# A change to a kernel

A Trainium2 kernel in raw Bass. Each change is traced through the code before it is run; then its result is given, and at the end why.

## The inputs

From the reference program:

~~~python
kernel_name = 'mk_dlrm_tower_d1_rec_r8_786a94'
~~~

The reference program's inputs, by name, type and shape:

~~~text
dense_ctx: float32 [2048, 16]
ids: int32 [2048, 27]
tbl_0: float32 [12500, 128]
tbl_1: float32 [12500, 128]
tbl_2: float32 [125000, 128]
tbl_3: float32 [12500, 128]
tbl_4: float32 [1000, 128]
tbl_5: float32 [1250, 128]
tbl_6: float32 [1250, 128]
tbl_7: float32 [12500, 128]
tbl_8: float32 [1250, 128]
tbl_9: float32 [12500, 128]
tbl_10: float32 [1250, 128]
tbl_11: float32 [1250, 128]
tbl_12: float32 [12500, 128]
tbl_13: float32 [1000, 128]
tbl_14: float32 [1250, 128]
tbl_15: float32 [12500, 128]
tbl_16: float32 [1250, 128]
tbl_17: float32 [12500, 128]
tbl_18: float32 [1000, 128]
tbl_19: float32 [1000, 128]
tbl_20: float32 [1250, 128]
tbl_21: float32 [1000, 128]
tbl_22: float32 [1000, 128]
tbl_23: float32 [1000, 128]
tbl_24: float32 [1250, 128]
tbl_25: float32 [1250, 128]
tbl_26: float32 [1250, 128]
W_top1: float32 [367, 512]
b_top1: float32 [512]
W_top2: float32 [512, 256]
b_top2: float32 [256]
W_top3: float32 [256, 1]
~~~

## The kernel

This version passes the check below.

~~~python
from contextlib import ExitStack
import concourse.bass as bass
from concourse import mybir
P = 128
F32 = mybir.dt.float32
F32R = mybir.dt.float32r
I32 = mybir.dt.int32
ONE_HOT = (4, 13, 18, 19, 21, 22, 23)
ROWS_PER_CHUNK = 125
DIRECT = 6
def feature_order(feats):
    return [f for f in range(feats) if f not in ONE_HOT] + list(ONE_HOT)
def input_order(feats, dense):
    order = feature_order(feats)
    rows = []
    for some in (range(DIRECT, feats), range(1, DIRECT)):
        for n in some:
            for m in range(n):
                a, b = sorted((order[m], order[n]))
                rows.append(b * (b - 1) // 2 + a)
    return rows + list(range(len(rows), len(rows) + dense))
ALU = mybir.AluOpType
ACT = mybir.ActivationFunctionType
def dlrm_tower(nc, dense, ids, idsT, tables, w1, b1, w2, b2, w3, y):
    B, FEATS = ids.shape
    D = tables[0].shape[1]
    DENSE = dense.shape[1]
    H1, H2 = w2.shape
    FLAT = w1.shape[0]
    PAIRS = FEATS * (FEATS - 1) // 2
    assert D == P and FLAT == PAIRS + DENSE
    TILE = P
    TT = 4
    BLOCK = TILE * TT
    BLOCKS = B // BLOCK
    ROWS = 32
    J = P // ROWS
    G = BLOCK // J
    GT = TILE // J
    N = FEATS - DIRECT
    XP = DIRECT * (DIRECT - 1) // 2
    MAIN = PAIRS - XP
    X_AT = P - ROWS
    PER_BANK = 4
    GATHERED = [f for f in range(FEATS) if f not in ONE_HOT]
    GF = len(GATHERED)
    QUADS = -(-GF // PER_BANK)
    HALF = BLOCK // 2
    HT = HALF // TILE
    O = len(ONE_HOT)
    R = ROWS_PER_CHUNK
    CHUNKS = [tables[f].shape[0] // R for f in ONE_HOT]
    MAXC = max(CHUNKS)
    GROUP = 2
    GROUPS = [c // GROUP for c in CHUNKS]
    GROUP_AT = [sum(GROUPS[:o]) for o in range(O + 1)]
    GH = GROUP_AT[O]
    SLOTS = 4
    ID_SLOTS = O
    STEPS = O + HT * QUADS
    STAGES = 4
    assert all(tables[f].shape[0] == R * c and c % GROUP == 0 for f, c in zip(ONE_HOT, CHUNKS))
    assert 2 * GH % SLOTS == 0
    UNIT = PER_BANK
    UNITS = GT // UNIT
    GRAM_BANKS = 3
    ZB = -(-N // PER_BANK)
    KC = -(-MAIN // P)
    MAIN_ROWS = [min(P, MAIN - k * P) for k in range(KC)]
    K_ROWS = MAIN_ROWS[:-1] + [X_AT + XP + DENSE]
    assert MAIN_ROWS[-1] <= X_AT and XP + DENSE <= ROWS and MAIN_ROWS[-1] >= X_AT - ROWS
    C1 = H1 // P
    C2 = H2 // P
    def quad(q):
        return range(q * PER_BANK, min(GF, (q + 1) * PER_BANK))
    X_QUADS = -(-DIRECT // PER_BANK)
    X_PAIRS = [(m, n) for n in range(1, DIRECT) for m in range(n)]
    PRODUCTS = 3
    assert XP % PRODUCTS == 0 and C2 <= KC - 1
    EMBT_BANKS = 3
    def tile_plan(t):
        mine = range(-(-O * t // HT), -(-O * (t + 1) // HT))
        plan = []
        for i, o in enumerate(mine):
            share = range(QUADS * i // len(mine), QUADS * (i + 1) // len(mine))
            plan += [("quad", t, q) for q in share] + [("one_hot", o)]
        return plan
    plans = [tile_plan(t) for t in range(HT)]
    last_plans = [[step for step in plan if step[0] == "quad"] for plan in plans]
    PREPARED = 3
    assert sum(map(len, plans)) == STEPS and O > PREPARED and O % ID_SLOTS == 0
    def same_bank(at, steps_before):
        if at >= EMBT_BANKS:
            return EMBT_BANKS
        return at + steps_before - max(k for k in range(steps_before) if k % EMBT_BANKS == at)
    BACK = [same_bank(at, 2 * STEPS) for at in range(EMBT_BANKS + 1)]
    assert BACK == [same_bank(at, O) for at in range(EMBT_BANKS + 1)]
    ctx = ExitStack()
    with ctx:
        def sb(name, shape, dt=F32):
            return ctx.enter_context(nc.sbuf_tensor(name, shape, dt))
        def ps(name, shape):
            return ctx.enter_context(nc.psum_tensor(name, shape, F32))
        def sem(name):
            return ctx.enter_context(nc.semaphore(name))
        idx = sb("idx", [P, TT, FEATS], I32)
        extra = sb("extra", [P, TT, XP + DENSE])
        products = sb("products", [P, PRODUCTS, D])
        emb = sb("emb", [P, 2, GF, D])
        tbl_space = sb("tbl_space", [P, 2, sum(CHUNKS), D], F32R)
        ids_rows = sb("ids_rows", [R, ID_SLOTS, HALF], I32)
        one_hot = sb("one_hot", [R, SLOTS, GROUP, HALF], F32R)
        row_i = sb("row_i", [R, 1], I32)
        minus_row = sb("minus_row", [R, 1])
        embT = sb("embT", [P, TT, TILE, ROWS])
        gram = sb("gram", [P, N, G])
        flatT = sb("flatT", [P, KC, BLOCK])
        h1T = sb("h1T", [P, C1, BLOCK])
        y_sb = sb("y_sb", [1, BLOCK])
        w1_sb = sb("w1_sb", [P, KC, H1])
        w2_sb = sb("w2_sb", [P, C1, H2])
        w3_sb = sb("w3_sb", [P, C2])
        b1_sb = sb("b1_sb", [P, C1])
        b2_sb = sb("b2_sb", [P, C2])
        ident = sb("ident", [P, P])
        flat = h1T[:, :, :].rearrange("p c n -> p (c n)")[:, 0:J * MAIN].rearrange("p (j k) -> p j k", j=J)
        h2T = flatT
        tbl_parts = tbl_space[0:R, :, :, :]
        space = tbl_space[:, :, :, :].rearrange("p a c d -> p (a c d)")
        sizes = [KC * H1, C1 * H2, KC * BLOCK, C1 * BLOCK]
        assert 2 * sum(sizes) <= 2 * sum(CHUNKS) * D
        w1_parts, w2_parts, x_parts, h1_parts = (
            space[:, 2 * sum(sizes[:i]):2 * sum(sizes[:i + 1])].rearrange("p (a k n) -> p a k n", a=2, k=k)
            for i, k in enumerate((KC, C1, KC, C1)))
        embT_feats = embT[:, :, :, :].rearrange("p t c f -> p t f c")
        gram_flat = gram[0:R, :, :].rearrange("p n g -> p (n g)")
        stage = [gram_flat[:, 0:MAXC * D], gram_flat[:, MAXC * D:2 * MAXC * D],
                 h1T[0:R, :, :].rearrange("p c n -> p (c n)")[:, 0:MAXC * D],
                 flatT[0:R, :, :].rearrange("p c n -> p (c n)")[:, 0:MAXC * D]]
        part_at = [sum(CHUNKS[:o]) for o in range(O)]
        embT_ps = [ps(f"embT_ps{i}", [P, 512]) for i in range(EMBT_BANKS)]
        gram_ps = [ps(f"gram_ps{i}", [P, 512]) for i in range(GRAM_BANKS)]
        late_ps = [ps(f"late_ps{i}", [P, 512]) for i in range(2)]
        end_z_ps = embT_ps + gram_ps
        end_flat_ps = [late_ps[1], late_ps[0], embT_ps[0]]
        end_h1_ps = gram_ps + [embT_ps[1]]
        end_h2_ps = [embT_ps[2], late_ps[1]]
        end_y_ps = late_ps[0]
        assert ZB <= len(end_z_ps) and KC <= len(end_flat_ps) and C1 <= len(end_h1_ps) and C2 <= len(end_h2_ps)
        END_Z_OF_ACT = (1, 4)
        WHOLE = [(slice(0, P), slice(0, KC - 1)), (slice(0, K_ROWS[-1]), slice(KC - 1, KC))]
        ident_zeroed = sem("ident_zeroed")
        ident_ready = sem("ident_ready")
        pad_zeroed = sem("pad_zeroed")
        weights_loaded = sem("weights_loaded")
        idx_loaded = [sem(f"idx_loaded{t}") for t in range(TT)]
        gathered = [[sem(f"gathered{b}_{q}") for q in range(QUADS)] for b in range(2)]
        gather_allowed = sem("gather_allowed")
        turned = sem("turned")
        row_dotted = sem("row_dotted")
        w1_gap_zeroed = sem("w1_gap_zeroed")
        flatT_gap_zeroed = sem("flatT_gap_zeroed")
        extra_turned = sem("extra_turned")
        extra_ready = sem("extra_ready")
        rows_numbered = sem("rows_numbered")
        minus_row_ready = sem("minus_row_ready")
        ids_relative = sem("ids_relative")
        staged = [sem(f"staged{i}") for i in range(STAGES)]
        high_ready = sem("high_ready")
        low_ready = sem("low_ready")
        ids_loaded = [sem(f"ids_loaded{i}") for i in range(ID_SLOTS)]
        one_hot_built = sem("one_hot_built")
        one_hot_used = sem("one_hot_used")
        embT_ready = sem("embT_ready")
        dotted = sem("dotted")
        gram_ready = sem("gram_ready")
        z_turned = sem("z_turned")
        flat_ready = sem("flat_ready")
        dense_loaded = sem("dense_loaded")
        flat_turned = sem("flat_turned")
        flatT_ready = sem("flatT_ready")
        h1_summed = sem("h1_summed")
        h1_ready = sem("h1_ready")
        h2_summed = sem("h2_summed")
        h2_ready = sem("h2_ready")
        y_summed = sem("y_summed")
        y_ready = sem("y_ready")
        y_stored = sem("y_stored")
        weights_high = sem("weights_high")
        weights_low = sem("weights_low")
        extra_high = sem("extra_high")
        act_flat_ready = sem("act_flat_ready")
        x_high = sem("x_high")
        x_low = sem("x_low")
        h1_high = sem("h1_high")
        h1_whole = sem("h1_whole")
        h1_low = sem("h1_low")
        block = ctx.enter_context(nc.Block())
        def each_block(eng, body):
            body(0)
            with eng.Fori(1, BLOCKS - 1) as s:
                body(s)
            body(BLOCKS - 1)
        def last(s):
            return isinstance(s, int) and s == BLOCKS - 1
        def alone(s, half):
            return last(s) and half == 1
        def steps(s, half, t):
            mine = last_plans if alone(s, half) else plans
            first_at = STEPS * half + sum(len(plan) for plan in mine[:t])
            for at, step in enumerate(mine[t], first_at):
                before = O + 2 * STEPS * s + at
                yield step[0], step[1:], at % EMBT_BANKS, before, before + 1 - BACK[min(at, EMBT_BANKS)]
        def copied(s, half, t):
            return [before for kind, _, _, before, _ in steps(s, half, t) if kind == "quad"][-1] + 1
        def z_after(o):
            return range(min(ZB, max(0, 2 * o - 1)), min(ZB, 2 * o + 1))
        def dots_to_flat(copy, bank, z):
            for i, n in enumerate(range(DIRECT + z * PER_BANK, DIRECT + min(N, (z + 1) * PER_BANK))):
                at = n * (n - 1) // 2 - XP
                done = copy(flat[:, :, at:at + n],
                            bank[:, i * P:(i + 1) * P].rearrange("p (j m) -> p j m", j=J)[:, :, 0:n])
            return done
        def to_order(rows):
            return rows.rearrange("r (j t g) -> r t g j", j=J, t=TT)
        def from_samples(rows):
            return rows.rearrange("r (t g j) -> r t g j", j=J, t=TT)
        def following(s, half):
            return (s, 1) if half == 0 else (s + 1, 0)
        def first(s):
            return isinstance(s, int) and s == 0
        @block.sync
        def _(sp):
            def load_idx(s, t):
                if not first(s):
                    sp.wait_ge(turned, QUADS * (TT * (s - 1) + t + 1))
                sp.dma_start(idx[:, t, :], ids[bass.ds(s * BLOCK + t * TILE, TILE), :]).then_inc(idx_loaded[t], 16)
            def load_ids(s, half, some):
                for o in some:
                    f = ONE_HOT[o]
                    if not (first(s) and half == 0 and o < ID_SLOTS):
                        sp.wait_ge(one_hot_built, GH * (2 * s + half - (o < ID_SLOTS)) +
                                   GROUP_AT[(o - ID_SLOTS) % O + 1])
                    src = idsT[f:f + 1, bass.ds(s * BLOCK + half * HALF, HALF)].to_broadcast([R, HALF])
                    sp.dma_start(ids_rows[:, o % ID_SLOTS, :], src).then_inc(ids_loaded[o % ID_SLOTS], 16)
            def load_dense(s):
                if not first(s):
                    sp.wait_ge(extra_turned, s)
                src = dense[bass.ds(s * BLOCK, BLOCK), :].rearrange("(t p) f -> p t f", t=TT)
                sp.dma_start(extra[:, :, XP:XP + DENSE], src).then_inc(dense_loaded, 16)
            load_idx(0, 0)
            load_ids(0, 0, range(ID_SLOTS))
            for t in range(1, TT):
                load_idx(0, t)
            load_ids(0, 0, range(ID_SLOTS, O))
            sp.wait_ge(w1_gap_zeroed, 1)
            for k in range(KC):
                sp.dma_start(w1_sb[0:MAIN_ROWS[k], k, :], w1[k * P:k * P + MAIN_ROWS[k], :]).then_inc(weights_loaded, 16)
            sp.dma_start(w1_sb[X_AT:X_AT + XP + DENSE, KC - 1, :], w1[MAIN:FLAT, :]).then_inc(weights_loaded, 16)
            sp.dma_start(w2_sb[:, :, :], w2.rearrange("(k p) n -> p k n", p=P)).then_inc(weights_loaded, 16)
            sp.dma_start(w3_sb[:, :], w3).then_inc(weights_loaded, 16)
            sp.dma_start(b1_sb[:, :], b1).then_inc(weights_loaded, 16)
            sp.dma_start(b2_sb[:, :], b2).then_inc(weights_loaded, 16)
            load_dense(0)
            load_ids(0, 1, range(O))
            with sp.Fori(1, BLOCKS) as s:
                for half in range(2):
                    load_ids(s, half, range(PREPARED))
                    for t in range(half * HT, (half + 1) * HT):
                        load_idx(s, t)
                    if half == 1:
                        load_dense(s)
                    load_ids(s, half, range(PREPARED, O))
        @block.gpsimd
        def _(pool):
            pool.memset(ident[:, :], 0.0).then_inc(ident_zeroed, 1)
            pool.wait_ge(ident_zeroed, 1)
            pool.affine_select(out=ident[:, :], in_=ident[:, :], compare_op=ALU.not_equal, fill=1.0, base=0,
                               pattern=[[-1, P]], channel_multiplier=1).then_inc(ident_ready, 1)
            pool.iota(row_i[:, :], pattern=[[0, 1]], base=0, channel_multiplier=-1).then_inc(rows_numbered, 1)
            def gathers(s):
                for t in range(TT):
                    pool.wait_ge(idx_loaded[t], 16 * (s + 1))
                    for q in range(QUADS):
                        if not (first(s) and t < 2):
                            pool.wait_ge(turned, QUADS * (TT * s + t - 2) + q + 1)
                            if q < X_QUADS:
                                pool.wait_ge(row_dotted, XP * (TT * s + t - 1))
                        pool.sem_inc(gather_allowed, 1)
                        for f in quad(q):
                            pool.indirect_dma_start(
                                emb[:, t % 2, f, :], None, tables[GATHERED[f]][:, :],
                                bass.IndirectOffsetOnAxis(ap=idx[:, t, GATHERED[f]:GATHERED[f] + 1], axis=0),
                            ).then_inc(gathered[t % 2][q], 16)
            each_block(pool, gathers)
        @block.tensor
        def _(pe):
            pe.wait_ge(ident_ready, 1)
            pe.wait_ge(pad_zeroed, TT)
            def bank_free(done):
                if not (isinstance(done, int) and done <= 0):
                    pe.wait_ge(embT_ready, done)
            def read_one_hot(s, half, o, bank, done):
                bank_free(done)
                if first(s) and half == 0:
                    pe.wait_ge(low_ready, o + 1)
                for i in range(GROUPS[o]):
                    k = GROUP_AT[o] + i
                    pe.wait_ge(one_hot_built, GH * (2 * s + half) + k + 1)
                    for c in range(GROUP):
                        chunk = i * GROUP + c
                        for part in range(2):
                            mm = pe.matmul(embT_ps[bank][:, 0:HALF], tbl_parts[:, part, part_at[o] + chunk, :],
                                           one_hot[:, (half * GH + k) % SLOTS, c, :],
                                           start=(chunk == 0 and part == 0),
                                           stop=(chunk == CHUNKS[o] - 1 and part == 1))
                    mm.then_inc(one_hot_used, 1)
            def turn(s, t, q, bank, done):
                pe.wait_ge(gathered[t % 2][q], 16 * len(quad(q)) * (2 * s + t // 2 + 1))
                bank_free(done)
                for i in range(len(quad(q))):
                    mm = pe.transpose(embT_ps[bank][:, i * P:(i + 1) * P], emb[:, t % 2, q * PER_BANK + i, :],
                                      ident[:, :])
                mm.then_inc(turned, 1)
            def dots(s, t):
                for u in range(UNITS):
                    same = u - GRAM_BANKS if u >= GRAM_BANKS else (UNITS - 1 - u) // GRAM_BANKS * GRAM_BANKS + u - UNITS
                    if not (first(s) and t == 0 and same < 0):
                        pe.wait_ge(gram_ready, UNITS * (TT * s + t) + same + 1)
                    for i in range(UNIT):
                        c = (u * UNIT + i) * J
                        o = gram_ps[u % GRAM_BANKS][:, i * J * N:(i + 1) * J * N]
                        mm = pe.matmul(o, embT[:, t, c:c + J, :], embT[:, t, c:c + J, DIRECT:FEATS],
                                         start=True, stop=True)
                    mm.then_inc(dotted, 1)
            def turn_extra(s):
                pe.wait_ge(row_dotted, XP * TT * (s + 1))
                pe.wait_ge(dense_loaded, 16 * (s + 1))
                if not first(s):
                    pe.wait_ge(*(h2_ready, C2 * s) if last(s) else (h1_ready, C1 * s))
                for t in range(TT):
                    mm = pe.transpose(late_ps[1][0:XP + DENSE, t * P:(t + 1) * P], extra[:, t, :], ident[:, :])
                mm.then_inc(extra_turned, 1)
            def turn_dots(s, z):
                if z == 0:
                    pe.wait_ge(gram_ready, UNITS * TT * (s + 1))
                    pe.wait_ge(extra_ready, s + 1)
                    if not first(s):
                        pe.wait_ge(y_ready, s)
                elif z >= 2:
                    pe.wait_ge(flat_ready, ZB * s + z - 1)
                for i, n in enumerate(range(z * PER_BANK, min(N, (z + 1) * PER_BANK))):
                    mm = pe.transpose(late_ps[(1 + z) % 2][:, i * P:(i + 1) * P], gram[:, n, :], ident[:, :])
                mm.then_inc(z_turned, 1)
            def turn_flat(s):
                pe.wait_ge(flat_ready, ZB * (s + 1))
                for k in range(KC):
                    if k >= 2:
                        pe.wait_ge(flatT_ready, KC * s + k - 1)
                    for j in range(J):
                        mm = pe.transpose(late_ps[(1 + ZB + k) % 2][0:MAIN_ROWS[k], j * P:(j + 1) * P],
                                          flat[:, j, k * P:k * P + MAIN_ROWS[k]], ident[:, :])
                    mm.then_inc(flat_turned, 1)
            def layer1(s):
                pe.wait_ge(flatT_ready, KC * (s + 1))
                pe.wait_ge(extra_ready, s + 1)
                pe.wait_ge(flatT_gap_zeroed, 1)
                for c in range(C1):
                    if c >= 2:
                        pe.wait_ge(h1_ready, C1 * s + c - 1)
                    for k in range(KC):
                        rows = K_ROWS[k]
                        mm = pe.matmul(late_ps[(1 + ZB + KC + c) % 2][:, :], w1_sb[0:rows, k, c * P:(c + 1) * P],
                                       flatT[0:rows, k, :], start=(k == 0), stop=(k == KC - 1))
                    mm.then_inc(h1_summed, 1)
            def layer2(s, after_extra):
                pe.wait_ge(h1_ready, C1 * (s + 1))
                for c in range(C2):
                    if c == 1 and after_extra:
                        pe.wait_ge(extra_ready, s + 2)
                    for k in range(C1):
                        mm = pe.matmul(late_ps[(1 + ZB + KC + C1 + c) % 2][:, :], w2_sb[:, k, c * P:(c + 1) * P],
                                         h1T[:, k, :], start=(k == 0), stop=(k == C1 - 1))
                    mm.then_inc(h2_summed, 1)
            def layer3(s):
                pe.wait_ge(h2_ready, C2 * (s + 1))
                for k in range(C2):
                    mm = pe.matmul(late_ps[(1 + ZB + KC + C1 + C2) % 2][0:1, :], w3_sb[:, k:k + 1], h2T[:, k, :],
                                     start=(k == 0), stop=(k == C2 - 1))
                mm.then_inc(y_summed, 1)
            def split_products(out, lhs, rhs, cols, rows, high_waits, low_wait):
                n = len(rows)
                terms = [(0, 0, k) for k in range(n)] + [(1, 0, k) for k in range(n)] + [(0, 1, k) for k in range(n)]
                for i, (a, b, k) in enumerate(terms):
                    if i < n and high_waits:
                        pe.wait_ge(*high_waits[k])
                    if i == 2 * n and low_wait:
                        pe.wait_ge(*low_wait)
                    mm = pe.matmul(out[:, :], lhs[0:rows[k], a, k, cols], rhs[0:rows[k], b, k, :],
                                   start=(i == 0), stop=(i == len(terms) - 1))
                return mm
            def end():
                s = BLOCKS - 1
                pe.wait_ge(gram_ready, UNITS * TT * BLOCKS)
                for z in range(ZB):
                    for i, n in enumerate(range(z * PER_BANK, min(N, (z + 1) * PER_BANK))):
                        mm = pe.transpose(end_z_ps[z][:, i * P:(i + 1) * P], gram[:, n, :], ident[:, :])
                    mm.then_inc(z_turned, 1)
                pe.wait_ge(flat_ready, ZB * BLOCKS - len(END_Z_OF_ACT))
                pe.wait_ge(act_flat_ready, len(END_Z_OF_ACT))
                pe.wait_ge(extra_ready, BLOCKS)
                pe.wait_ge(y_ready, s)
                for k in range(KC):
                    for j in range(J):
                        mm = pe.transpose(end_flat_ps[k][0:MAIN_ROWS[k], j * P:(j + 1) * P],
                                          flat[:, j, k * P:k * P + MAIN_ROWS[k]], ident[:, :])
                    mm.then_inc(flat_turned, 1)
                pe.wait_ge(weights_low, len(WHOLE) + 1)
                for c in range(C1):
                    split_products(end_h1_ps[c], w1_parts, x_parts, slice(c * P, (c + 1) * P), K_ROWS,
                                   c == 0 and [(x_high, k + 1) for k in range(KC)],
                                   c == 0 and (x_low, KC)).then_inc(h1_summed, 1)
                for c in range(C2):
                    split_products(end_h2_ps[c], w2_parts, h1_parts, slice(c * P, (c + 1) * P), [P] * C1,
                                   c == 0 and [(h1_high, k + 1) for k in range(C1)],
                                   c == 0 and (h1_low, C1)).then_inc(h2_summed, 1)
                for k in range(C2):
                    pe.wait_ge(h2_ready, C2 * s + k + 1)
                    mm = pe.matmul(end_y_ps[0:1, :], w3_sb[:, k:k + 1], h2T[:, k, :],
                                   start=(k == 0), stop=(k == C2 - 1))
                mm.then_inc(y_summed, 1)
            def tile(s, half, t):
                for kind, what, bank, _, done in steps(s, half, t):
                    if kind == "quad":
                        turn(s, half * HT + what[0], what[1], bank, done)
                        continue
                    o = what[0]
                    read_one_hot(*following(s, half), o, bank, done)
                    if half == 0 and not first(s):
                        for z in z_after(o):
                            turn_dots(s - 1, z)
                        if o == O - 2:
                            turn_flat(s - 1)
                if half == 0 and t == 1 and not first(s):
                    layer1(s - 1)
                if half == 1 and t == 1:
                    turn_extra(s)
                    if not first(s) and not last(s):
                        layer2(s - 1, True)
                pe.wait_ge(embT_ready, copied(s, half, t))
                dots(s, half * HT + t)
                if alone(s, half) and t == 0:
                    layer2(s - 1, False)
            def body(s):
                for half in range(2):
                    for t in range(HT):
                        tile(s, half, t)
                if first(s):
                    pe.wait_ge(weights_loaded, 16 * (KC + 5))
                else:
                    layer3(s - 1)
            for o in range(O):
                read_one_hot(0, 0, o, o % EMBT_BANKS, o - EMBT_BANKS + 1)
            each_block(pe, body)
            end()
        @block.vector
        def _(dve):
            dve.memset(w1_sb[X_AT - ROWS:X_AT, KC - 1, :], 0.0).then_inc(w1_gap_zeroed, 1)
            for t in range(TT):
                dve.memset(embT[:, t, :, FEATS:ROWS], 0.0).then_inc(pad_zeroed, 1)
            def split_low(o):
                at = slice(part_at[o], part_at[o] + CHUNKS[o])
                raw = stage[o % STAGES][:, 0:CHUNKS[o] * D].rearrange("p (c d) -> p c d", d=D)
                dve.wait_ge(high_ready, o + 1)
                dve.tensor_tensor(tbl_parts[:, 1, at, :], raw, tbl_parts[:, 0, at, :].bitcast(F32),
                                  ALU.subtract).then_inc(low_ready, 1)
            def build(s, half, o):
                dve.wait_ge(ids_relative, O * (2 * s + half) + o + 1)
                for i in range(GROUPS[o]):
                    k = GROUP_AT[o] + i
                    if not (first(s) and half == 0 and k < SLOTS):
                        dve.wait_ge(one_hot_used, GH * (2 * s + half) + k - SLOTS + 1)
                    for c in range(GROUP):
                        chunk = i * GROUP + c
                        done = dve.tensor_scalar(one_hot[:, (half * GH + k) % SLOTS, c, :],
                                                 ids_rows[:, o % ID_SLOTS, :].bitcast(F32),
                                                 float(R * chunk), None, ALU.is_equal)
                    done.then_inc(one_hot_built, 1)
            def copy_dots(s, z):
                if z == 0 and not first(s):
                    dve.wait_ge(h2_summed, C2 * s)
                dve.wait_ge(z_turned, ZB * s + z + 1)
                done = dots_to_flat(dve.tensor_copy, late_ps[(1 + z) % 2], z)
                done.then_inc(flat_ready, 1)
            def dot_rows(s, t):
                for q in range(X_QUADS):
                    dve.wait_ge(gathered[t % 2][q], 16 * len(quad(q)) * (2 * s + t // 2 + 1))
                if t == 0 and not first(s):
                    dve.wait_ge(extra_turned, s)
                for i, (m, n) in enumerate(X_PAIRS):
                    if not (first(s) and t == 0 and i < PRODUCTS):
                        dve.wait_ge(row_dotted, XP * (TT * s + t) + i - PRODUCTS + 1)
                    dve.tensor_tensor_reduce(
                        out=products[:, i % PRODUCTS, :], in0=emb[:, t % 2, m, :], in1=emb[:, t % 2, n, :],
                        scale=1.0, scalar=0.0, op0=ALU.mult, op1=ALU.add,
                        accum_out=extra[:, t, i:i + 1]).then_inc(row_dotted, 1)
            def tile(s, half, t):
                for kind, what, _, _, _ in steps(s, half, t):
                    if kind == "one_hot":
                        o = what[0]
                        build(*following(s, half), o)
                        if half == 0 and not first(s) and o >= 1:
                            for z in z_after(o - 1):
                                copy_dots(s - 1, z)
                    if kind == "quad" and what[1] == X_QUADS - 1:
                        dot_rows(s, half * HT + t)
            def body(s):
                for half in range(2):
                    for t in range(HT):
                        tile(s, half, t)
            def low(part, whole, high, done):
                dve.tensor_tensor(part, whole, high.bitcast(F32), ALU.subtract).then_inc(done, 1)
            def end():
                for i, (rows, ks) in enumerate(WHOLE):
                    dve.wait_ge(weights_high, i + 1)
                    low(w1_parts[rows, 1, ks, :], w1_sb[rows, ks, :], w1_parts[rows, 0, ks, :], weights_low)
                dve.wait_ge(weights_high, len(WHOLE) + 1)
                low(w2_parts[:, 1, :, :], w2_sb[:, :, :], w2_parts[:, 0, :, :], weights_low)
                dve.wait_ge(extra_high, 1)
                low(to_order(x_parts[X_AT:K_ROWS[-1], 1, KC - 1, :]), from_samples(late_ps[1][0:XP + DENSE, :]),
                    to_order(x_parts[X_AT:K_ROWS[-1], 0, KC - 1, :]), extra_ready)
                dve.wait_ge(h2_summed, C2 * (BLOCKS - 1))
                for z in range(ZB):
                    if z not in END_Z_OF_ACT:
                        dve.wait_ge(z_turned, ZB * (BLOCKS - 1) + z + 1)
                        dots_to_flat(dve.tensor_copy, end_z_ps[z], z).then_inc(flat_ready, 1)
                for k in range(KC):
                    dve.wait_ge(x_high, k + 1)
                    rows = slice(0, MAIN_ROWS[k])
                    low(x_parts[rows, 1, k, :], end_flat_ps[k][rows, :], x_parts[rows, 0, k, :], x_low)
                for c in range(C1):
                    dve.wait_ge(h1_whole, c + 1)
                    low(h1_parts[:, 1, c, :], h1T[:, c, :], h1_parts[:, 0, c, :], h1_low)
            for o in range(O):
                if o == 0:
                    build(0, 0, o)
                split_low(o)
                if o > 0:
                    build(0, 0, o)
            dve.memset(flatT[X_AT - ROWS:X_AT, KC - 1, :], 0.0).then_inc(flatT_gap_zeroed, 1)
            each_block(dve, body)
            end()
        @block.scalar
        def _(act):
            SPLIT_AHEAD = 2
            def load_table(o):
                f = ONE_HOT[o]
                act.dma_start(stage[o % STAGES][:, 0:CHUNKS[o] * D].rearrange("p (c d) -> p c d", d=D),
                              tables[f].rearrange("(c p) d -> p c d", p=R)).then_inc(staged[o % STAGES], 16)
            def split_high(o):
                raw = stage[o % STAGES][:, 0:CHUNKS[o] * D].rearrange("p (c d) -> p c d", d=D)
                act.wait_ge(staged[o % STAGES], 16 * (o // STAGES + 1))
                act.copy(tbl_parts[:, 0, part_at[o]:part_at[o] + CHUNKS[o], :], raw).then_inc(high_ready, 1)
            def prepare(s, half, o):
                act.wait_ge(ids_loaded[o % ID_SLOTS], 16 * (O // ID_SLOTS * (2 * s + half) + o // ID_SLOTS + 1))
                ids_of = ids_rows[:, o % ID_SLOTS, :]
                act.activation(ids_of.bitcast(F32), ids_of, ACT.Identity, bias=minus_row[:, :]).then_inc(ids_relative, 1)
            def prepare_after(s, half, o):
                if o + PREPARED < O:
                    prepare(s, half, o + PREPARED)
                elif not alone(s, half):
                    prepare(*following(s, half), o + PREPARED - O)
            def copy_one_hot(s, half, o, bank):
                act.wait_ge(one_hot_used, GH * (2 * s + half) + GROUP_AT[o + 1])
                act.copy(embT_feats[:, half * HT:(half + 1) * HT, GF + o, :],
                         embT_ps[bank][:, 0:HALF].rearrange("p (t c) -> p t c", t=HT)).then_inc(embT_ready, 1)
            def copy_turned(s, t, q, bank):
                n = len(quad(q))
                act.wait_ge(turned, QUADS * (TT * s + t) + q + 1)
                act.copy(embT_feats[:, t, quad(q)[0]:quad(q)[0] + n, :],
                         embT_ps[bank][:, 0:n * P].rearrange("p (f c) -> p f c", f=n)).then_inc(embT_ready, 1)
            def copy_gram(s, t):
                if t == 0 and not first(s):
                    act.wait_ge(z_turned, ZB * s)
                for u in range(UNITS):
                    act.wait_ge(dotted, UNITS * (TT * s + t) + u + 1)
                    g = t * GT + u * UNIT
                    for j in range(J):
                        rows = slice(j * ROWS, (j + 1) * ROWS)
                        src = gram_ps[u % GRAM_BANKS][rows, 0:UNIT * J * N].rearrange(
                            "p (g j n) -> p g j n", g=UNIT, j=J)[:, :, j, :]
                        dst = gram[rows, :, g:g + UNIT].rearrange("p n g -> p g n")
                        done = act.copy(dst, src)
                    done.then_inc(gram_ready, 1)
            def copy_extra(s):
                act.wait_ge(extra_turned, s + 1)
                if last(s):
                    act.copy(to_order(x_parts[X_AT:K_ROWS[-1], 0, KC - 1, :]),
                             from_samples(late_ps[1][0:XP + DENSE, :])).then_inc(extra_high, 1)
                else:
                    act.copy(to_order(flatT[X_AT:K_ROWS[-1], KC - 1, :]),
                             from_samples(late_ps[1][0:XP + DENSE, :])).then_inc(extra_ready, 1)
            def copy_flat(s):
                for k in range(KC):
                    act.wait_ge(flat_turned, KC * s + k + 1)
                    if k == KC - 1:
                        act.wait_ge(flatT_gap_zeroed, 1)
                    act.copy(flatT[0:MAIN_ROWS[k], k, :],
                             late_ps[(1 + ZB + k) % 2][0:MAIN_ROWS[k], :]).then_inc(flatT_ready, 1)
            def relu1(s):
                for c in range(C1):
                    act.wait_ge(h1_summed, C1 * s + c + 1)
                    act.activation(h1T[:, c, :], late_ps[(1 + ZB + KC + c) % 2][:, :], ACT.Relu,
                                   bias=b1_sb[:, c:c + 1]).then_inc(h1_ready, 1)
            def relu2(s):
                for c in range(C2):
                    act.wait_ge(h2_summed, C2 * s + c + 1)
                    act.activation(h2T[:, c, :], late_ps[(1 + ZB + KC + C1 + c) % 2][:, :], ACT.Relu,
                                   bias=b2_sb[:, c:c + 1]).then_inc(h2_ready, 1)
            def split_weights():
                for rows, ks in WHOLE:
                    act.copy(w1_parts[rows, 0, ks, :], w1_sb[rows, ks, :]).then_inc(weights_high, 1)
                act.copy(w2_parts[:, 0, :, :], w2_sb[:, :, :]).then_inc(weights_high, 1)
                for part in range(2):
                    gap = slice(X_AT - ROWS, X_AT)
                    act.copy(x_parts[gap, part, KC - 1, :], flatT[gap, KC - 1, :])
            def end():
                s = BLOCKS - 1
                act.wait_ge(h2_summed, C2 * s)
                for z in END_Z_OF_ACT:
                    act.wait_ge(z_turned, ZB * s + z + 1)
                    dots_to_flat(act.copy, end_z_ps[z], z).then_inc(act_flat_ready, 1)
                for k in range(KC):
                    act.wait_ge(flat_turned, KC * s + k + 1)
                    rows = slice(0, MAIN_ROWS[k])
                    act.copy(x_parts[rows, 0, k, :], end_flat_ps[k][rows, :]).then_inc(x_high, 1)
                for c in range(C1):
                    act.wait_ge(h1_summed, C1 * s + c + 1)
                    act.activation(h1_parts[:, 0, c, :], end_h1_ps[c][:, :], ACT.Relu,
                                   bias=b1_sb[:, c:c + 1]).then_inc(h1_high, 1)
                    act.activation(h1T[:, c, :], end_h1_ps[c][:, :], ACT.Relu,
                                   bias=b1_sb[:, c:c + 1]).then_inc(h1_whole, 1)
                for c in range(C2):
                    act.wait_ge(h2_summed, C2 * s + c + 1)
                    act.activation(h2T[:, c, :], end_h2_ps[c][:, :], ACT.Relu,
                                   bias=b2_sb[:, c:c + 1]).then_inc(h2_ready, 1)
                store(s, end_y_ps)
            def store(s, bank):
                act.wait_ge(y_summed, s + 1)
                if not first(s):
                    act.wait_ge(y_stored, 16 * s)
                act.copy(y_sb[0:1, :].rearrange("a (g j) -> a j g", j=J),
                         bank[0:1, :].rearrange("a (j g) -> a j g", j=J),
                         ).then_inc(y_ready, 1)
                act.wait_ge(y_ready, s + 1)
                act.dma_start(y[bass.ds(s * BLOCK, BLOCK), :].rearrange("n a -> a n"),
                              y_sb[0:1, :]).then_inc(y_stored, 16)
            def tile(s, half, t):
                for kind, what, bank, _, _ in steps(s, half, t):
                    if kind == "quad":
                        copy_turned(s, half * HT + what[0], what[1], bank)
                        continue
                    o = what[0]
                    copy_one_hot(*following(s, half), o, bank)
                    prepare_after(*following(s, half), o)
                    if half == 0 and not first(s) and o == O - 2:
                        copy_flat(s - 1)
                if half == 0 and t == 1 and not first(s):
                    relu1(s - 1)
                if half == 1 and t == 1:
                    copy_extra(s)
                    if not first(s) and not last(s):
                        relu2(s - 1)
                copy_gram(s, half * HT + t)
                if alone(s, half) and t == 0:
                    split_weights()
                    relu2(s - 1)
            def body(s):
                for half in range(2):
                    if not (first(s) and half == 0):
                        act.wait_ge(dotted, UNITS * HT * (2 * s + half))
                    for t in range(HT):
                        tile(s, half, t)
                if first(s):
                    act.wait_ge(weights_loaded, 16 * (KC + 5))
                else:
                    store(s - 1, late_ps[(1 + ZB + KC + C1 + C2) % 2])
            for o in range(STAGES):
                load_table(o)
            act.wait_ge(rows_numbered, 1)
            act.copy(minus_row[:, :], row_i[:, :]).then_inc(minus_row_ready, 1)
            act.wait_ge(minus_row_ready, 1)
            for o in range(SPLIT_AHEAD):
                split_high(o)
                prepare(0, 0, o)
            for o in range(SPLIT_AHEAD, PREPARED):
                prepare(0, 0, o)
            for o in range(O):
                if o + SPLIT_AHEAD < O:
                    split_high(o + SPLIT_AHEAD)
                copy_one_hot(0, 0, o, o % EMBT_BANKS)
                prepare_after(0, 0, o)
                if o + STAGES < O:
                    load_table(o + STAGES)
            act.wait_ge(low_ready, O)
            each_block(act, body)
            end()
            act.wait_ge(y_stored, 16 * BLOCKS)
def kernel(**inputs):
    import numpy as np
    import concourse.bacc as bacc
    from concourse.bass_utils import run_bass_kernel_spmd
    arrays = {name: np.ascontiguousarray(a) for name, a in inputs.items()}
    for name in ("b_top1", "b_top2", "W_top3"):
        arrays[name] = np.ascontiguousarray(arrays[name].reshape(-1, P).T)
    order = input_order(arrays["ids"].shape[1], arrays["dense_ctx"].shape[1])
    arrays["W_top1"] = np.ascontiguousarray(arrays["W_top1"][order])
    arrays["idsT"] = np.ascontiguousarray(arrays["ids"].T)
    nc = bacc.Bacc("TRN2", target_bir_lowering=False, num_devices=1)
    ap = {name: nc.dram_tensor(f"in_{name}", a.shape, mybir.dt.from_np(a.dtype), kind="ExternalInput").ap()
          for name, a in arrays.items()}
    feats = arrays["ids"].shape[1]
    y = nc.dram_tensor("out_y", (arrays["ids"].shape[0], 1), F32, kind="ExternalOutput").ap()
    dlrm_tower(nc, ap["dense_ctx"], ap["ids"], ap["idsT"], [ap[f"tbl_{f}"] for f in range(feats)], ap["W_top1"], ap["b_top1"],
               ap["W_top2"], ap["b_top2"], ap["W_top3"], y)
    r = run_bass_kernel_spmd(nc, [{f"in_{name}": a for name, a in arrays.items()}], core_ids=[0])
    return r.results[0]["out_y"]
~~~

## The check

Each version is built for the chip and then run in the instruction-level simulator with its race detector on. The run must end, and the outputs must be finite and agree with the reference within bounds. A version can fail by a data race, a semaphore race, a deadlock, NaN or inf, wrong values, a read of memory that it has not written, or a refusal by the build. The simulator fills memory that was never written with NaN and refuses most reads of bytes that still belong to an earlier tile.

## Change 1, to the kernel above

~~~diff
--- before.py
+++ after.py
@@ -193,7 +193,6 @@
         x_high = sem("x_high")
         x_low = sem("x_low")
         h1_high = sem("h1_high")
-        h1_whole = sem("h1_whole")
         h1_low = sem("h1_low")
         block = ctx.enter_context(nc.Block())
         def each_block(eng, body):
@@ -373,10 +372,10 @@
                         mm = pe.matmul(late_ps[(1 + ZB + KC + c) % 2][:, :], w1_sb[0:rows, k, c * P:(c + 1) * P],
                                        flatT[0:rows, k, :], start=(k == 0), stop=(k == KC - 1))
                     mm.then_inc(h1_summed, 1)
-            def layer2(s, after_extra):
+            def layer2(s):
                 pe.wait_ge(h1_ready, C1 * (s + 1))
                 for c in range(C2):
-                    if c == 1 and after_extra:
+                    if c == 1:
                         pe.wait_ge(extra_ready, s + 2)
                     for k in range(C1):
                         mm = pe.matmul(late_ps[(1 + ZB + KC + C1 + c) % 2][:, :], w2_sb[:, k, c * P:(c + 1) * P],
@@ -399,6 +398,12 @@
                     mm = pe.matmul(out[:, :], lhs[0:rows[k], a, k, cols], rhs[0:rows[k], b, k, :],
                                    start=(i == 0), stop=(i == len(terms) - 1))
                 return mm
+            def split_layer2(s, banks):
+                done = C1 * (s - (BLOCKS - 2))
+                for c in range(C2):
+                    split_products(banks[c], w2_parts, h1_parts, slice(c * P, (c + 1) * P), [P] * C1,
+                                   c == 0 and [(h1_high, done + k + 1) for k in range(C1)],
+                                   c == 0 and (h1_low, done + C1)).then_inc(h2_summed, 1)
             def end():
                 s = BLOCKS - 1
                 pe.wait_ge(gram_ready, UNITS * TT * BLOCKS)
@@ -420,10 +425,7 @@
                     split_products(end_h1_ps[c], w1_parts, x_parts, slice(c * P, (c + 1) * P), K_ROWS,
                                    c == 0 and [(x_high, k + 1) for k in range(KC)],
                                    c == 0 and (x_low, KC)).then_inc(h1_summed, 1)
-                for c in range(C2):
-                    split_products(end_h2_ps[c], w2_parts, h1_parts, slice(c * P, (c + 1) * P), [P] * C1,
-                                   c == 0 and [(h1_high, k + 1) for k in range(C1)],
-                                   c == 0 and (h1_low, C1)).then_inc(h2_summed, 1)
+                split_layer2(s, end_h2_ps)
                 for k in range(C2):
                     pe.wait_ge(h2_ready, C2 * s + k + 1)
                     mm = pe.matmul(end_y_ps[0:1, :], w3_sb[:, k:k + 1], h2T[:, k, :],
@@ -446,18 +448,21 @@
                 if half == 1 and t == 1:
                     turn_extra(s)
                     if not first(s) and not last(s):
-                        layer2(s - 1, True)
+                        layer2(s - 1)
                 pe.wait_ge(embT_ready, copied(s, half, t))
                 dots(s, half * HT + t)
                 if alone(s, half) and t == 0:
-                    layer2(s - 1, False)
+                    pe.wait_ge(h1_ready, C1 * s)
+                    pe.wait_ge(weights_low, len(WHOLE) + 1)
+                    split_layer2(s - 1, [late_ps[(1 + ZB + KC + C1 + c) % 2] for c in range(C2)])
+                    layer3(s - 1)
             def body(s):
                 for half in range(2):
                     for t in range(HT):
                         tile(s, half, t)
                 if first(s):
                     pe.wait_ge(weights_loaded, 16 * (KC + 5))
-                else:
+                elif not last(s):
                     layer3(s - 1)
             for o in range(O):
                 read_one_hot(0, 0, o, o % EMBT_BANKS, o - EMBT_BANKS + 1)
@@ -518,14 +523,22 @@
                 for half in range(2):
                     for t in range(HT):
                         tile(s, half, t)
+                    if last(s) and half == 0:
+                        weight_lows()
+                        h1_lows(s - 1)
             def low(part, whole, high, done):
                 dve.tensor_tensor(part, whole, high.bitcast(F32), ALU.subtract).then_inc(done, 1)
-            def end():
+            def h1_lows(s):
+                for c in range(C1):
+                    dve.wait_ge(h1_ready, C1 * s + c + 1)
+                    low(h1_parts[:, 1, c, :], h1T[:, c, :], h1_parts[:, 0, c, :], h1_low)
+            def weight_lows():
                 for i, (rows, ks) in enumerate(WHOLE):
                     dve.wait_ge(weights_high, i + 1)
                     low(w1_parts[rows, 1, ks, :], w1_sb[rows, ks, :], w1_parts[rows, 0, ks, :], weights_low)
                 dve.wait_ge(weights_high, len(WHOLE) + 1)
                 low(w2_parts[:, 1, :, :], w2_sb[:, :, :], w2_parts[:, 0, :, :], weights_low)
+            def end():
                 dve.wait_ge(extra_high, 1)
                 low(to_order(x_parts[X_AT:K_ROWS[-1], 1, KC - 1, :]), from_samples(late_ps[1][0:XP + DENSE, :]),
                     to_order(x_parts[X_AT:K_ROWS[-1], 0, KC - 1, :]), extra_ready)
@@ -538,9 +551,7 @@
                     dve.wait_ge(x_high, k + 1)
                     rows = slice(0, MAIN_ROWS[k])
                     low(x_parts[rows, 1, k, :], end_flat_ps[k][rows, :], x_parts[rows, 0, k, :], x_low)
-                for c in range(C1):
-                    dve.wait_ge(h1_whole, c + 1)
-                    low(h1_parts[:, 1, c, :], h1T[:, c, :], h1_parts[:, 0, c, :], h1_low)
+                h1_lows(BLOCKS - 1)
             for o in range(O):
                 if o == 0:
                     build(0, 0, o)
@@ -624,6 +635,13 @@
                 for part in range(2):
                     gap = slice(X_AT - ROWS, X_AT)
                     act.copy(x_parts[gap, part, KC - 1, :], flatT[gap, KC - 1, :])
+            def split_relu1(s, banks):
+                for c in range(C1):
+                    act.wait_ge(h1_summed, C1 * s + c + 1)
+                    act.activation(h1_parts[:, 0, c, :], banks[c][:, :], ACT.Relu,
+                                   bias=b1_sb[:, c:c + 1]).then_inc(h1_high, 1)
+                    act.activation(h1T[:, c, :], banks[c][:, :], ACT.Relu,
+                                   bias=b1_sb[:, c:c + 1]).then_inc(h1_ready, 1)
             def end():
                 s = BLOCKS - 1
                 act.wait_ge(h2_summed, C2 * s)
@@ -634,12 +652,7 @@
                     act.wait_ge(flat_turned, KC * s + k + 1)
                     rows = slice(0, MAIN_ROWS[k])
                     act.copy(x_parts[rows, 0, k, :], end_flat_ps[k][rows, :]).then_inc(x_high, 1)
-                for c in range(C1):
-                    act.wait_ge(h1_summed, C1 * s + c + 1)
-                    act.activation(h1_parts[:, 0, c, :], end_h1_ps[c][:, :], ACT.Relu,
-                                   bias=b1_sb[:, c:c + 1]).then_inc(h1_high, 1)
-                    act.activation(h1T[:, c, :], end_h1_ps[c][:, :], ACT.Relu,
-                                   bias=b1_sb[:, c:c + 1]).then_inc(h1_whole, 1)
+                split_relu1(s, end_h1_ps)
                 for c in range(C2):
                     act.wait_ge(h2_summed, C2 * s + c + 1)
                     act.activation(h2T[:, c, :], end_h2_ps[c][:, :], ACT.Relu,
@@ -666,15 +679,19 @@
                     if half == 0 and not first(s) and o == O - 2:
                         copy_flat(s - 1)
                 if half == 0 and t == 1 and not first(s):
-                    relu1(s - 1)
+                    if last(s):
+                        split_weights()
+                        split_relu1(s - 1, [late_ps[(1 + ZB + KC + c) % 2] for c in range(C1)])
+                    else:
+                        relu1(s - 1)
                 if half == 1 and t == 1:
                     copy_extra(s)
                     if not first(s) and not last(s):
                         relu2(s - 1)
                 copy_gram(s, half * HT + t)
                 if alone(s, half) and t == 0:
-                    split_weights()
                     relu2(s - 1)
+                    store(s - 1, late_ps[(1 + ZB + KC + C1 + C2) % 2])
             def body(s):
                 for half in range(2):
                     if not (first(s) and half == 0):
@@ -683,7 +700,7 @@
                         tile(s, half, t)
                 if first(s):
                     act.wait_ge(weights_loaded, 16 * (KC + 5))
-                else:
+                elif not last(s):
                     store(s - 1, late_ps[(1 + ZB + KC + C1 + C2) % 2])
             for o in range(STAGES):
                 load_table(o)
~~~

### Trace

1. Hunks in order.
- `h1_whole` is removed.
- `layer2` loses its flag, and its c==1 wait on `extra_ready` becomes unconditional.
- New PE `split_layer2`: `w2_parts`, `h1_parts`, `h1_high`, `h1_low`, `h2_summed`. `end` calls it.
- PE last block, half 1, t 0: `layer2` becomes `split_layer2`, then `layer3(s - 1)`. `body` skips the late `layer3`.
- DVE: `weight_lows` and `h1_lows(s - 1)` run after half 0 of the last block, and `h1_lows` waits on `h1_ready`.
- ACT: new `split_relu1`. `split_weights` moves to half 0, t 1 of the last block, before it. `store(s - 1)` moves to half 1, t 0.

2. Sizes. ONE_HOT reaches 23. The asserts need MAIN's last piece between 64 and 96 and ZB ≤ 6. FEATS=27 meets them: PAIRS=351, XP=15, MAIN=336, KC=3, MAIN_ROWS=[128,128,80], N=21, ZB=6. Then GF=20, QUADS=5, O=7, STEPS=17. FEATS=24, 25 and 26 leave 5, 29 and 54 rows, 28 leaves 107, and 31 needs ZB=7, so 27 is the value.

3. Are the tables still being read when `split_weights` overwrites `tbl_space`? In half 0 of the last block, `read_one_hot(*following(s, half), ...)` reads for (s,1). Plan t=1 is q0, oh4, q1, q2, oh5, q3, q4, oh6. ACT's `copy_one_hot` for o=6 waits `one_hot_used >= GH*(2s+1)+GH`, the final increment, and half 1 uses `last_plans` with no one-hots. All table reads are finished, and DVE's writes follow `weights_high`. The overlay is free.

4. Counts. `h1_ready` is C1*(BLOCKS-2) before `split_relu1(s-1)` and C1*(BLOCKS-1) after. `h1_lows(s-1)` waits C1*(s-1)+c+1; `end` waits C1*(BLOCKS-1)+c+1. For `split_layer2`, `done` is 0 for BLOCKS-2 and C1 for BLOCKS-1, matching `h1_high` and `h1_low`. `weights_low` reaches len(WHOLE)+1=3 once. These values agree.

5. PSUM. `split_relu1` reads each bank twice, and `h1_ready` rides on the second read, so `layer1`'s `C1 * s + c - 1` wait covers both. `split_layer2` starts after `pe.wait_ge(h1_ready, C1 * s)`. `layer3` waits `h2_ready` C2*s before writing its bank. `turn_extra` takes `late_ps[1]` after the same h2 wait; h2 and y banks start at (10+C1)%2, and the y result is protected in `end` by `pe.wait_ge(y_ready, s)` before `end_flat_ps`. If y were in bank 1, `turn_extra` would matter: C1+C2 parity decides, y bank being (10+C1+C2)%2. `layer1` and h2 fit `end_h1_ps` (4) and `end_h2_ps` (2). The original `turn_extra` precedes `layer2` on the alternating cycle, and `layer2`'s c==1 wait on `extra_ready` means bank 1 is h2's c=1 bank; thus C1 is even, C2=2, and y is bank 0. No clash.

6. Rewrites. `h1T` aliases `flat`. DVE reads `h1T` in `h1_lows(s-1)`, PE waits `h1_low` before `h2_summed`, and both `end` writers wait `h2_summed` C2*(BLOCKS-1). `h1_parts` is rewritten after the same wait. `y_sb` is guarded by `y_stored`.

7. Cycles? DVE after half 0 waits for `weights_high` and `h1_ready`. ACT gives both once PE runs `layer1(s-1)`, which PE reaches in half 0, t 1 and which needs only `flatT_ready`, `extra_ready`, `flatT_gap_zeroed` and the earlier `h1_ready`. PE's wait for `h1_low` comes in half 1, t 0. ACT's `store(s-1)` waits `y_summed` from the moved `layer3`, issued after `h2_ready` from the `relu2` just before it. No loop. `weight_lows` is defined before `each_block` runs.

8. Operands of the moved `split_weights`. `w1_sb` and `w2_sb` are covered by ACT's `weights_loaded` wait in block 0. The last copies are `act.copy(x_parts[gap, part, KC - 1, :], flatT[gap, KC - 1, :])`, with gap = rows 64..95. Who last wrote `flatT[64:96, 2]`? DVE's memset, and `copy_flat`, which writes `flatT[0:80, 2, :]`. Rows 64..79 are common.

9. Is the `copy_flat(s-1)` write, incrementing `flatT_ready`, ordered before that read? It is issued after oh5 in the same tile. Afterwards ACT runs copies of q3, q4 and oh6, three weight copies, then the gap copies. The placement before was after `relu1(s-1)`, whose `h1_summed` wait follows PE's `pe.wait_ge(flatT_ready, KC * (s + 1))`. That chain ordered it. Now `split_weights` stands in front of those waits.

10. Can another wait supply the order?
- `flat_turned` for k=2 follows `flatT_ready` of k=0 only.
- q3 with index b has done=b-2, meaning copies through q1; q4's means through q2; oh6's means through oh5. The oh5 copy is issued ahead of `copy_flat`, so none says anything about k=2.
- oh6's `one_hot_used` rests on `one_hot_built`, which needs `ids_relative`. The final prepare for (s,1) is issued at o=3, since `o + PREPARED < O` fails for 4..6 and `alone` stops the rest.
- DVE's `copy_dots` finishes by o=4 and waits on `z_turned`, not on ACT's flatT writes.
No semaphore path carries the k=2 write back to ACT.

11. Does ACT's own FIFO order it? The Trainium skill's VectorE page reports that a same-engine read after write is stale without a semaphore, including a ScalarE accumulator output used as the next scale; it also says one intervening DVE op removes the staleness, so silicon might hide this at six instructions' distance. Issue order alone is still no semaphore order. The kernel waits on its own engine elsewhere: `minus_row_ready` on ACT, and `row_dotted` on DVE even for `products` slots three instructions apart. An unsynchronised pair is thus what a race detector can report.

12. Values would otherwise be harmless: rows 64..79 of `x_parts` are overwritten in `end`, and rows 80..95 stay zero. A wrong-value failure is unlikely; the overlap of accesses remains.

13. Ranking: the only open place is the ACT read of `flatT[64:80, 2, :]` against ACT's unawaited `copy_flat` write, present on every schedule of the last block. Tables, banks, counts and progress all close. The forecast is a data race, with some doubt whether distance on the same queue excuses it.

Verdict before the run: it fails with a data race (chance of passing: 27 in 100).

### Result

The version failed with a data race.

~~~text
RaceCondition: Single-core race (core 0)
READ(flatT) without proper synchronization with prior op WRITE(flatT) which is Activation instruction #638, but this READ is only synchronized with Activation instructions through #636.
Prior Instruction I-5846 : ACT TensorCopy wait:S[flatT_gap_zeroed]>=1 out=[dt.float32@flatT_set+1024:[[1536, 80], [1, 512]]] in=[dt.float32@late_ps1_set:[[512, 80], [1, 512]]]  update:S[flatT_ready]++1
Current Instruction I-5856 : ACT TensorCopy out=[dt.float32r@tbl_space_set+923648:[[14336, 32], [1, 512]]] in=[dt.float32@flatT_set+99328:[[1536, 32], [1, 512]]] 
~~~

## Trying a fix

Steps 8 to 10 found this: I-5856 is the gap copy from `flatT`, I-5846 the `copy_flat` write for `k` = 2 (Activation #638), and existing waits reach only #636. The moved `split_weights` needs the final `flatT_ready` count before its gap copies.

~~~diff
--- before.py
+++ after.py
@@ -633,4 +633,5 @@
                     act.copy(w1_parts[rows, 0, ks, :], w1_sb[rows, ks, :]).then_inc(weights_high, 1)
                 act.copy(w2_parts[:, 0, :, :], w2_sb[:, :, :]).then_inc(weights_high, 1)
+                act.wait_ge(flatT_ready, KC * (BLOCKS - 1))
                 for part in range(2):
                     gap = slice(X_AT - ROWS, X_AT)
~~~

`copy_flat` runs for blocks 0 to BLOCKS-2, each adding KC, so the count is reached exactly by the k=2 write, already issued on ACT. The wait therefore orders both gap copies and cannot deadlock. The remaining risk is a second fault hidden behind the first in the early `split_relu1`, `split_layer2` or `store`; their h1, h2 and y counts, banks and aliases appear closed, so a pass is likely. Chance of passing: 88 in 100.

The patched version passed the check.

The pass confirms that the wait orders the `k` = 2 write before both gap copies, and the check found no second fault; the patched version was not run on a chip. The patch cures the fault and keeps the whole change. ACT gives up only running the gap copies while its own `flatT` write is open. Placing the gap loop after `split_relu1` would also order it, through the `h1_summed` waits.

## Why change 1 failed

The message sets the rule: ACT issue order does not count as synchronization. Before the change, `relu1`'s `h1_summed` wait supplied the order, since `layer1` starts after the full `flatT_ready` count. No version was run on a chip; by the code the race should not change the output, because `end()` overwrites rows 64 to 79 in both parts of `x_parts` before PE reads them.

The trace in hindsight. The forecast was right. Step 9 decided it, by asking which wait still stood between `copy_flat` and the gap copies; step 10 found none. The six instructions counted in step 11 fit I-5846 and I-5856, whose ids leave room for nine. The message's stride 1536 and its 80 rows confirm KC=3 and the 80 of step 2, and the offset 99328 is 64*1536+1024. The result settles step 13's doubt: for the race detector, distance on one queue does not excuse the pair. Step 5 infers an even C1 and C2=2 from the code; the message's offset 923648 = 64*14336+6144 fits H1=512 and H2=256, so C1=4 and C2=2. The pass of the patched version bears out the steps on tables, banks, counts and progress (3 to 7).

To carry over. When a block of copies is moved ahead of another call on the same engine, list the waits inside the call it now precedes. Check whether one of them was the only order between an earlier write, on that engine or another, and a read in the moved block, partial row overlaps included.
